# A change to a kernel

A Trainium2 kernel in raw Bass. Each change is traced through the code before it is run; then its result is given, and at the end why.

## The inputs

From the reference program:

~~~python
kernel_name = 'mk_prb_d1_jaxref_r4_d640e3'
~~~

The reference program's inputs, by name, type and shape:

~~~text
L0_attn_hidden_states: float32 [16, 512, 256]
L0_attn_up_w: float32 [512, 256]
L0_attn_gate_w: float32 [512, 256]
L0_attn_conv_w: float32 [512, 4]
L0_attn_conv_b: float32 [512]
L0_attn_q_w: float32 [64, 512]
L0_attn_k_w: float32 [64, 512]
L0_attn_g_w: float32 [64, 512]
L0_attn_g_b: float32 [64]
L0_attn_tau_w: float32 [64, 512]
L0_attn_tau_b: float32 [64]
L0_attn_ig_w1: float32 [16, 512]
L0_attn_ig_w2: float32 [512, 16]
L0_attn_ig_b2: float32 [512]
L0_attn_residual_weight: float32 [512]
L0_attn_norm_weight: float32 [512]
L0_attn_down_w: float32 [256, 512]
L0_ffn_w1_w: float32 [1024, 256]
L0_ffn_w1_s: float32 [1024]
L0_ffn_w2_w: float32 [1024, 256]
L0_ffn_w2_s: float32 [1024]
L0_ffn_h1_w: float32 [1024, 1024]
L0_ffn_h1_s: float32 [1024]
L0_ffn_h2_w: float32 [1024, 1024]
L0_ffn_h2_s: float32 [1024]
L0_ffn_w3_w: float32 [256, 1024]
L0_ffn_w3_s: float32 [256]
~~~

## The kernel

This version passes the check below. Parts that the changes do not touch are left out, as marked.

~~~python
from contextlib import ExitStack
import concourse.bass as bass
import numpy as np
from concourse import mybir
F32 = mybir.dt.float32
F32R = mybir.dt.float32r
ALU = mybir.AluOpType
ACT = mybir.ActivationFunctionType
P = 128
B, T, H = 16, 512, 256
DI, K, R, W = 512, 64, 16, 4
F = 1024
CH = 128
NC = 2
N = CH * NC
HALVES = T // N
# ... lines 17 to 22 stand in the diff
SLOTS = 8
LOG_DEG = 10
CHUNKS = (["up"] + [f"w1{k}" for k in range(2)] + [f"w2{k}" for k in range(2)] + ["gate", "proj", "comb"]
# ... lines 26 to 28 left out
COMB = CHUNKS.index("comb")
# ... lines 30 to 32 left out
def log1p_ratio():
    e = (np.cos(np.pi * (np.arange(400) + 0.5) / 400) + 1) / 2
    c = np.polynomial.Chebyshev.fit(e, np.log1p(e) / e, LOG_DEG, domain=[0, 1])
    return [float(x) for x in c.convert(kind=np.polynomial.Polynomial).coef]
class Signal:
    def __init__(self, sem, per_half, primed=0):
        self.sem, self.n, self.primed = sem, per_half, primed
    def at(self, half, k=None):
        seq, place = half
        k = self.n if k is None else k
        return seq * (HALVES * self.n) + (place * self.n + k + self.primed)
class SeqSignal:
    def __init__(self, sem, per_seq):
        self.sem, self.n = sem, per_seq
    def at(self, seq, k=None):
        return seq * self.n + (self.n if k is None else k)
def layer_program(nc, x, stage_w, ig1t, ig2t, convw, convb, projb, resw, normw, s1, s2, sh1, sh2, s3, ident,
                  masks, out):
    ctx = ExitStack()
    with ctx:
        def sb(name, shape, dt=F32):
            return ctx.enter_context(nc.sbuf_tensor(name, shape, dt))
        def sig(name, per_half, primed=0):
            return Signal(ctx.enter_context(nc.semaphore(name)), per_half, primed)
        def seq_sig(name, per_seq):
            return SeqSignal(ctx.enter_context(nc.semaphore(name)), per_seq)
        def sem(name):
            return ctx.enter_context(nc.semaphore(name))
# ... lines 61 to 70 left out
        whi = sb("whi", [P, len(SPLIT), STAGE], F32R)
        wlo = sb("wlo", [P, len(SPLIT), STAGE], F32R)
# ... lines 73 to 80 left out
        resw_s = sb("resw_s", [P, DB])
        normw_s = sb("normw_s", [P, DB])
        s1_s, s2_s = sb("s1_s", [P, FB]), sb("s2_s", [P, FB])
# ... lines 84 to 92 stand in the diff
        inexact_sum = sb("inexact_sum", [P, 1])
        general = sb("general", [1, 1], mybir.dt.int32)
        xin = sb("xin", [P, HALVES, NC, H])
# ... lines 96 to 98 left out
        hid1_place = next_place()
        hid1h, hid1l = sb("hid1h", [P, FB, N], F32R), sb("hid1l", [P, FB, N], F32R)
        stage_more = at_same_place("stage_more", [P, 2, STAGE], F32, hid1_place)
# ... lines 102 to 108 stand in the diff
        shift = sb("shift", [P, DB, N])
        lie_off(7)
        parth, partl = sb("parth", [P, DB, N], F32R), sb("partl", [P, DB, N], F32R)
# ... lines 112 to 122 stand in the diff
        att = sb("att", [P, NC, CH])
        atth, attl = sb("atth", [P, 2, CH], F32R), sb("attl", [P, 2, CH], F32R)
        stateh, statel = sb("stateh", [P, DI], F32R), sb("statel", [P, DI], F32R)
        kdq = sb("kdq", [P, N], F32R)
        kd, qhl = kdq[:].rearrange("p (c a k) -> p c a k", c=NC, a=2), kdq[:]
        state_low, state = mixed[0:K, 0:DI], mixed[0:K, DI:2 * DI]
        stats = sb("stats", [P, NC, 6])
        mv = sb("mv", [P, NC, 2])
# ... lines 131 to 157 stand in the diff
        gelu1_d, hid1_hi, gelu2_d, hid2_hi = sig("gelu1_d", FB), sig("hid1_hi", 4), sig("gelu2_d", FB), sig("hid2_hi", 4)
        sq_d, xg_hi, ln_hi = sig("sq_d", 1), sig("xg_hi", 1), sig("ln_hi", 1, 1)
        conv_d, l1_d, hid0_lo, shift_lo = sig("conv_d", DB * (W - 1)), sig("l1_d", FB), sig("hid0_lo", 4), sig("shift_lo", 1)
        z_lo = sig("z_lo", 1)
# ... lines 162 to 172 stand in the diff
        msq_d, fin_d, stat_d, var_d, xn_d, ln_lo = (sig("msq_d", 1, 1), sig("fin_d", 5, 5), sig("stat_d", 3, 3),
                                                    sig("var_d", 1, 1), sig("xn_d", 1, 1), sig("ln_lo", 1, 1))
# ... lines 175 to 196 stand in the diff
        @block.sync
        def _(sp):
            sp.sem_inc(x_out[1], 16)
            for n in range(len(CHUNKS)):
                if n == SLOTS - 1:
# ... lines 202 to 204 left out
                if n >= SLOTS:
                    sp.wait_ge(prep_act, n - SLOTS + 1)
                    sp.wait_ge(prep_dve, n - SLOTS + 1)
                sp.dma_start(stage_slot(n), stage_w[n]).then_inc(stage_in[n % SLOTS], 16)
            def load_weights(me, i):
# ... lines 210 to 213 left out
                else:
                    used, m_used = LOADS[i - 2]
                    mm = {"w1": l1_mm, "h1": h1_mm, "h2": h2_mm}[used]
                    sp.wait_ge(mm.sem, mm.at(me, m_used + 1))
                if name == "w3":
                    src, dst = stage_w[CHUNKS.index(f"w3{m}")], stream[:, i % 2, :]
                else:
                    first, n = CHUNKS.index(name + "0"), 4 if name == "w1" else FB
# ... lines 222 to 253 left out
        def _(pool):
# ... lines 255 to 257 left out
            pool.memset(later_k[:], 1.0).then_inc(prep_pool, 1)
            pool.wait_ge(prep_pool, 1)
            def normalise(me):
                pool.wait_ge(var_d.sem, var_d.at(me))
# ... lines 262 to 267 stand in the diff
                    normalise(me)
                pool.wait_ge(msq_d.sem, msq_d.at(me))
# ... lines 270 to 277 left out
        def _(pe):
            def wide(o, pairs, start=True, stop=True):
                for i, (a, b) in enumerate(pairs):
                    mm = pe.matmul(o, a, b, start=start and i == 0, stop=stop and i == len(pairs) - 1)
# ... lines 282 to 321 left out
            for h in range(HB):
                for d in range(DB):
                    mm = pe.matmul(ab[0][:, h * R:(h + 1) * R], stage_slot(COMB)[:, d * H + h * P:d * H + (h + 1) * P],
                                   ig1w[:, d, :], start=(d == 0), stop=(d == DB - 1))
            mm.then_inc(prep_pe, 1)
            def ln_transpose(me, first=False):
# ... lines 328 to 330 left out
                for h in range(HB):
                    for c in range(NC):
                        mm = pe.transpose(ab[2][:, h * N + c * CH:h * N + (c + 1) * CH], xn[:, c, h * P:(h + 1) * P], ident_s[:])
# ... lines 334 to 337 left out
            def half(seq, p, last, exact):
# ... lines 339 to 342 left out
                pairs = []
# ... lines 344 to 354 left out
                def layer1(m):
# ... lines 356 to 362 left out
                    for j, w in enumerate(("w1", "w2")):
                        pairs = []
# ... lines 365 to 367 left out
                        mm = wide(fb[m % 4][:, j * N:(j + 1) * N], pairs)
                    mm.then_inc(l1_mm.sem, 1)
                def gate(b):
# ... lines 371 to 374 left out
                    for m in (2 * b, 2 * b + 1):
                        pairs = []
                        for k in range(HB):
                            pairs += three(*split_w("gate", k, m * P, (m + 1) * P, DI), xh[:, k, :], xl[:, k, :])
                        mm = wide(ab[2 + b][:, (m % 2) * N:(m % 2 + 1) * N], pairs)
# ... lines 380 to 394 left out
                for c in range(NC):
                    pe.wait_ge(x_ev.sem, x_ev.at(me))
                    for d in range(DB):
                        mm = pe.transpose(ab[c][:, d * P:(d + 1) * P], xbuf[:, d, W - 1 + c * CH:W - 1 + (c + 1) * CH], ident_s[:])
# ... lines 399 to 403 left out
                for j in range(2):
                    pairs = []
# ... lines 406 to 408 left out
                    mm = wide(ab[2][:, j * N:(j + 1) * N], pairs)
                mm.then_inc(pr_mm.sem, 1)
                def hidden_first(name, ih, il, done, in_hi, in_lo):
                    for m in range(2):
                        loaded(exact, me, name, m)
                    for k in range(FB):
# ... lines 415 to 417 left out
                        for m in range(2):
                            wb = ffn_weight(exact, name, k, m)
                            mm = wide(fb[0][:, m * N:(m + 1) * N], [(wb, a) for a in parts(exact, ih[:, k, :], il[:, k, :])],
                                      start=(k == 0 and m == 0), stop=(k == FB - 1 and m == 1))
                            if k == FB - 1:
                                mm.then_inc(done.sem, 1)
                def hidden(name, b, ih, il, done):
                    for m in (2 * b, 2 * b + 1):
                        loaded(exact, me, name, m)
                        for k in range(FB):
                            wb = ffn_weight(exact, name, k, m)
                            mm = wide(fb[b][:, (m % 2) * N:(m % 2 + 1) * N],
                                      [(wb, a) for a in parts(exact, ih[:, k, :], il[:, k, :])], start=(k == 0), stop=(k == FB - 1))
                        mm.then_inc(done.sem, 1)
                for b in range(4):
                    pe.wait_ge(l1_d.sem, l1_d.at(me, b + 5))
                    if b == 0:
                        hidden_first("h1", hid0h, hid0l, h1_mm, hid0_hi, hid0_lo)
                    else:
# ... lines 437 to 454 stand in the diff
                    pe.wait_ge(kd_lo.sem, kd_lo.at(seq))
# ... lines 456 to 461 stand in the diff
                        pe.matmul(ab[3][rows(0), :], kd[:, c, 0, :], vl[:, c, :], start=False, stop=False)
                    pe.matmul(ab[3][:], hi_lo[1], vh[:, 1, :], start=False, stop=True).then_inc(su_mm.sem, 1)
                def outputs():
                    pe.wait_ge(vhi_d.sem, vhi_d.at(me))
                    pe.wait_ge(vlo_d.sem, vlo_d.at(me))
# ... lines 467 to 472 stand in the diff
                        pe.wait_ge(st_lo.sem, st_lo.at(seq))
                        pe.wait_ge(q_lo.sem, q_lo.at(seq))
                    for d in range(DB):
                        o = ab[d // 2][:, (d % 2) * N:(d % 2 + 1) * N]
                        cols = slice(d * P, (d + 1) * P)
                        first = [(vh[:, 0, cols], atth[:]), (vh[:, 0, cols], attl[:]), (vl[:, 0, cols], atth[:])]
                        if p == 1:
                            first += [(stateh[:, cols], qhl), (statel[:, cols], qhl)]
                        wide(o, first, stop=False)
                        mm = pe.matmul(o[:, CH:N], v[:, 1, cols], att[:, 1, :], start=False, stop=True)
                        if d % 2 == 1:
                            mm.then_inc(ot_mm.sem, 1)
# ... lines 485 to 496 left out
                for k in range(FB):
# ... lines 498 to 505 left out
                    for c in range(NC):
                        t = slice(c * CH, (c + 1) * CH)
                        mm = wide(fb[2 * c][:, 0:H], [(a, wb) for a in parts(exact, hid0h[:, k, t], hid0l[:, k, t])],
# ... lines 509 to 514 left out
                for c in range(NC):
                    t = slice(c * CH, (c + 1) * CH)
                    pairs = []
# ... lines 518 to 520 left out
                    mm = wide(ab[3][:, c * H:(c + 1) * H], pairs)
# ... lines 522 to 524 left out
                for c in range(NC):
                    mm = pe.matmul(fb[1][:, c:c + 1], sqsum[:, c * CH:(c + 1) * CH], ones[:, 0:1], start=True, stop=True)
# ... lines 527 to 543 left out
        def _(act):
# ... lines 545 to 549 left out
            for n, name in enumerate(CHUNKS):
# ... lines 551 to 558 left out
                if name == "down":
                    for d in range(DB):
                        mul = act.activation(whi[:, SPLIT[name], d * H:(d + 1) * H], stage_slot(n)[:, d * H:(d + 1) * H], ACT.Copy,
                                             scale=normw_s[:, d:d + 1])
# ... lines 563 to 567 left out
            def half(seq, p, last):
                me, prev = (seq, p), (seq, p - 1)
                act.preload_act_table_set("silu_and_others")
                for b in range(2):
# ... lines 572 to 576 left out
                    for d in (2 * b, 2 * b + 1):
                        act.activation(shift[:, d, :], xbuf[:, d, 0:N], ACT.Identity, bias=convb_s[:, d:d + 1],
                                       scale=convw_s[:, d, 0:1]).then_inc(tap0.sem, 1)
# ... lines 580 to 621 left out
                for c in range(NC):
                    act.activation(t3[rows(c), :], ab[2][K:P, N + c * CH:N + (c + 1) * CH], ACT.Tanh, bias=projb_half[K:P, :],
                                   scale=0.5).then_inc(qk_ev.sem, 1)
                act.preload_act_table_set("natural_log_exp_and_others")
                act.wait_ge(gs.sem, gs.at(me, G_ABS))
                act.activation(t4, t4, ACT.Exp).then_inc(exp_d.sem, 1)
                act.activation(t5, t1, ACT.Exp, scale=-1.0).then_inc(exp_d.sem, 1)
                for c in range(NC):
                    act.activation(k_s[rows(c), :], ab[2][K:P, c * CH:(c + 1) * CH], ACT.Copy).then_inc(qk_ev.sem, 1)
                for c in range(NC):
                    act.activation(q_s[rows(c), :], ab[2][0:K, c * CH:(c + 1) * CH], ACT.Copy, scale=0.5 * K ** -0.5).then_inc(qk_ev.sem, 1)
                act.wait_ge(v_d.sem, v_d.at(me))
                used = NC if p == 0 else 1
                act.activation(vh[:, 0:used, :], v[:, 0:used, :], ACT.Copy).then_inc(vhi_d.sem, 1)
                act.wait_ge(gs.sem, gs.at(me, G_POLY + 4))
                act.activation(t5, t5, ACT.Ln).then_inc(ln_d.sem, 1)
                act.wait_ge(gs.sem, gs.at(me, G_POLY + 9))
                act.activation(t2, t2, ACT.Exp).then_inc(it_d.sem, 1)
                act.wait_ge(gs.sem, gs.at(me, G_POLY + 10))
                act.activation(t1, bsum, ACT.Exp, scale=-1.0).then_inc(dec_d.sem, 1)
                act.activation(t5, bsum, ACT.Exp, bias=nbt[:]).then_inc(dec_d.sem, 1)
                if p == 0:
# ... lines 644 to 653 stand in the diff
                    if free is not None:
                        act.wait_ge(*free)
                    for j in range(2):
                        act.activation(raw[:, b % 2, j, :], fb[b][:, j * N:(j + 1) * N], ACT.Gelu,
                                       scale=scales[:, 2 * b + j:2 * b + j + 1]).then_inc(done.sem, 1)
                    act.wait_ge(done.sem, done.at(me, 2 * b + 2))
                    high(raw[:, b % 2, :, :], dst, b, done_hi)
                for b in range(4):
                    lo = (hid0_lo, b + 3) if b < 2 else (hid1_lo, b - 1)
                    gelu(h1_mm, sh1_s, hid1h, b, gelu1_d, hid1_hi, (lo[0].sem, lo[0].at(me, lo[1])))
                if p == 1:
                    act.wait_ge(qs_d.sem, qs_d.at(seq))
                    act.activation(qhl[rows(0), :].rearrange("p (c t) -> p c t", c=NC), qs, ACT.Copy).then_inc(q_hi.sem, 1)
                act.wait_ge(rkn_d.sem, rkn_d.at(me))
                act.activation(atth[:, 1, :], ab[3][:, 0:CH], ACT.Copy, scale=rkn[:, 0:1]).then_inc(cross_hi.sem, 1)
                if p == 0:
                    for c in range(NC):
                        act.activation(kd[:, c, 0, :], ab[2][:, c * K:(c + 1) * K], ACT.Copy, scale=rkn[:, c:c + 1]).then_inc(kd_hi.sem, 1)
                for b in range(4):
                    lo = (hid1_lo, b + 3) if b < 2 else (hid2_lo, b - 1)
                    if b == 3:
                        act.wait_ge(xg_d.sem, xg_d.at(me))
                        act.activation(parth[:], sgate[:], ACT.Copy).then_inc(xg_hi.sem, 1)
# ... lines 677 to 683 stand in the diff
                if not (last and p == HALVES - 1):
                    ln_high(me)
                act.activation(sq[:], sgate[:], ACT.Square).then_inc(sq_d.sem, 1)
                if p == 0:
                    act.wait_ge(st_sum.sem, st_sum.at(seq))
                    act.activation(stateh[rows(0), :], state, ACT.Copy)
                    act.activation(stateh[rows(1), :], state, ACT.Copy).then_inc(st_hi.sem, 1)
# ... lines 691 to 697 left out
        def _(dve):
# ... lines 699 to 701 left out
            def low(dst, src, hi):
                return dve.tensor_tensor(dst, src, hi.bitcast(F32), ALU.subtract)
# ... lines 704 to 713 left out
            def variances(me):
# ... lines 715 to 718 left out
                dve.tensor_scalar(varp[:], mv[:, :, 1], EPS, None, ALU.add).then_inc(var_d.sem, 1)
            def normalise(me):
# ... lines 721 to 723 left out
                for c in range(NC):
                    ts = dve.tensor_scalar(xn[:, c, :], xin[:, nxt, c, :], mv[:, c, 0:1], rstd[:, c:c + 1], ALU.subtract, ALU.mult)
                ts.then_inc(xn_d.sem, 1)
            def ln_low(me):
                dve.wait_ge(ln_hi.sem, ln_hi.at(me))
                low(xntl[:], ab[2][:].rearrange("p (h t) -> p h t", h=HB), xnth[:]).then_inc(ln_lo.sem, 1)
            flags = hid0l[:].rearrange("p (a f) t -> p a (f t)", a=2)
            for n, name in enumerate(CHUNKS):
                if name == "comb":
# ... lines 733 to 741 stand in the diff
                        dve.tensor_scalar(zs[t, :], xbuf[t, 0, 0:N], float(part != 1), None, ALU.add)
                    dve.tensor_copy(ig2s[:].rearrange("p (a t) -> p a t", a=2), xbuf[0:ZK, 0:2, 0:N]).then_inc(ig2_d, 1)
# ... lines 744 to 748 left out
                    low(ig2s[2 * Z:ZK, :], ig2raw[:], ig2s[0:R + 1, :])
                    dve.tensor_scalar(projb_half[:], projb_s[:], 0.5, None, ALU.mult)
                    low(combl[:], ab[0][:, 0:HB * R].rearrange("p (h r) -> p h r", h=HB), combh[:]).then_inc(prep_dve, 1)
# ... lines 752 to 760 left out
                dve.wait_ge(stage_in[n % SLOTS], 16 * (n // SLOTS + 1))
                dve.wait_ge(prep_act, n + 1)
                if name in SPLIT:
# ... lines 764 to 769 left out
                    else:
                        low(wlo[:, SPLIT[name], :], stage_slot(n), whi[:, SPLIT[name], :]).then_inc(prep_dve, 1)
# ... lines 772 to 780 left out
            def half(seq, p, last):
# ... lines 782 to 819 left out
                def done(ins):
                    step[0] += 1
                    ins.then_inc(gs.sem, 1)
# ... lines 823 to 841 left out
                dve.wait_ge(exp_d.sem, exp_d.at(me, 1))
# ... lines 843 to 855 left out
                dve.wait_ge(exp_d.sem, exp_d.at(me, 2))
                done(dve.tensor_tensor(t5, bsum, t5, ALU.mult))
                done(dve.tensor_tensor(t4, bsum, t4, ALU.mult))
                need(step[0])
                done(dve.tensor_tensor(bsum, t4, t1, ALU.add))
                done(dve.tensor_tensor(t5, t5, t1, ALU.add))
                dve.wait_ge(qk_ev.sem, qk_ev.at(me, NC))
                done(dve.tensor_scalar(t3, t3, 1.0, 0.5, ALU.add, ALU.mult))
                need(step[0])
                done(dve.tensor_tensor(t1, bsum, t3, ALU.mult))
                dve.wait_ge(ln_d.sem, ln_d.at(me))
                done(dve.tensor_tensor(t2, t5, t2, ALU.add))
                need(G_POLY + 6)
                done(dve.tensor_tensor_scan(bsum, ones[:], t1, 0.0, ALU.mult, ALU.add))
# ... lines 870 to 929 stand in the diff
                if p == 1:
                    dve.wait_ge(q_hi.sem, q_hi.at(seq))
                    low(qhl[rows(1), :].rearrange("p (c t) -> p c t", c=NC), qs,
                        qhl[rows(0), :].rearrange("p (c t) -> p c t", c=NC)).then_inc(q_lo.sem, 1)
                dve.wait_ge(cross_hi.sem, cross_hi.at(me))
                dve.scalar_tensor_tensor(attl[:, 1, :], ab[3][:, 0:CH], rkn[:, 0:1], atth[:, 1, :].bitcast(F32), ALU.mult,
                                         ALU.subtract).then_inc(cross_lo.sem, 1)
                if p == 0:
                    dve.wait_ge(kd_hi.sem, kd_hi.at(seq))
# ... lines 939 to 952 stand in the diff
                def outputs(b):
                    dve.wait_ge(ot_mm.sem, ot_mm.at(me, b + 1))
                    for d in (2 * b, 2 * b + 1):
                        o = dve.scalar_tensor_tensor(shift[:, d, :], shift[:, d, :], resw_s[:, d:d + 1], ab[b][:, (d % 2) * N:(d % 2 + 1) * N],
                                                     ALU.mult, ALU.add)
                    o.then_inc(o_d.sem, 1)
                hidden_low(hid0l, hid0h, 0, hid2_hi, hid2_lo)
# ... lines 960 to 962 left out
                hidden_low(hid0l, hid0h, 1, hid2_hi, hid2_lo)
# ... lines 964 to 966 left out
                dve.tensor_tensor(sgate[:], sgate[:], shift[:], ALU.mult).then_inc(xg_d.sem, 1)
                hidden_low(hid0l, hid0h, 2, hid2_hi, hid2_lo)
                if p == 0:
                    dve.wait_ge(st_copy.sem, st_copy.at(seq))
                    dve.tensor_tensor(state, ab[3][rows(0), :], state_low, ALU.add).then_inc(st_sum.sem, 1)
                dve.wait_ge(xg_hi.sem, xg_hi.at(me))
                low(partl[:], sgate[:], parth[:]).then_inc(xg_lo.sem, 1)
# ... lines 974 to 977 left out
                dve.tensor_reduce(sqsum, sq.rearrange("p d t -> p t d"), mybir.AxisListType.X, ALU.add).then_inc(sqsum_d.sem, 1)
                dve.wait_ge(w3_mm.sem, w3_mm.at(me))
                for c in range(NC):
                    dve.tensor_tensor(ffn[:, c, :], fb[2 * c][:, 0:H], s3_s[:], ALU.mult).then_inc(fin_d.sem, 1)
                dve.wait_ge(fin_d.sem, fin_d.at(me, 2))
                dve.tensor_tensor(xin[:, p, :, :], xin[:, p, :, :], ffn[:], ALU.add).then_inc(fin_d.sem, 1)
# ... lines 984 to 999 left out
def kernel(**inputs):
# ... lines 1001 to 1005 left out
    def blocks(w):
# ... lines 1007 to 1020 left out
    masks = _np.zeros((P, LEVELS, UP), _np.float32)
    for i in range(LEVELS):
        m = CH >> (i + 1)
        upper = token[token // m % 2 == 1]
# ... lines 1025 to 1045 left out
        args.append(nc.dram_tensor(name, v.shape, _mybir.dt.from_np(v.dtype), kind="ExternalInput").ap())
# ... lines 1047 to 1051 left out
~~~

## The check

Each version is built for the chip and then run in the instruction-level simulator with its race detector on. The run must end, and the outputs must be finite and agree with the reference within bounds. A version can fail by a data race, a semaphore race, a deadlock, NaN or inf, wrong values, a read of memory that it has not written, or a refusal by the build. The simulator fills memory that was never written with NaN and refuses most reads of bytes that still belong to an earlier tile.

## Change 1, to the kernel above

~~~diff
--- before.py
+++ after.py
@@ -17,6 +17,8 @@
 HB, DB, FB = H // P, DI // P, F // P
 LEVELS = 7
 UP = CH // 2
+MOVING = 3 * CH // 2
+STEP = (32, 8, 2)
 EPS = 1e-5
 KEPS2 = 1e-24
 STAGE = 1024
@@ -84,9 +86,10 @@
         sh1_s, sh2_s = sb("sh1_s", [P, FB]), sb("sh2_s", [P, FB])
         s3_s = sb("s3_s", [P, H])
         ident_s = sb("ident_s", [P, P])
-        masks_s = sb("masks_s", [P, LEVELS, UP])
+        pair_mask = sb("pair_mask", [P, UP])
+        in_block = [sb(f"in_block{m}", [P, CH // m]) for m in (2, 8, 32)]
+        sub_block = [sb(f"sub_block{m}", [P, 4]) for m in (2, 8)]
         ones = sb("ones", [P, CH])
-        pair_ones = sb("pair_ones", [P, NC])
         minus_half = sb("minus_half", [P, NC])
         stream = at_same_place("stream", [P, 2, STAGE], F32, wwhole_place)
         inexact = sb("inexact", [P, len(WHOLE)])
@@ -102,7 +105,7 @@
         ig2raw = at_same_place("ig2raw", [R + 1, DI], F32, hid1_place + 4 * FB * N)
         mixed = sb("mixed", [P, 4 * N])
         silu1 = mixed[:].rearrange("p (a t) -> p a t", a=4)
-        mprod = mixed[:, 0:NC * LEVELS * UP].rearrange("p (c l u) -> p c l u", c=NC, l=LEVELS)
+        mprod = mixed[:, 0:NC * UP].rearrange("p (c u) -> p c u", c=NC)
         ffn = mixed[:, 0:NC * H].rearrange("p (c h) -> p c h", c=NC)
         raw = sb("raw", [P, 2, 2, N])
         xbuf = sb("xbuf", [P, DB, W - 1 + N])
@@ -112,11 +115,14 @@
         sgate = sb("sgate", [P, DB, N])
         zs = sb("zs", [ZK, N], F32R)
         v = sb("v", [P, NC, DI])
-        small = sb("small", [P, 8, CH])
+        small = sb("small", [P, UP + 8 * CH])
         work = sb("work", [P, DB * N + NC * H + N])
         tanhv = work[:, 0:NC * DI].rearrange("p (c d) -> p c d", c=NC)
-        lev = work[:, 0:LEVELS * CH].rearrange("p (l t) -> p l t", l=LEVELS)
-        levq = work[:, LEVELS * CH:LEVELS * (CH + UP)].rearrange("p (l t) -> p l t", l=LEVELS)
+        lev_k = [work[:, i * CH:(i + 1) * CH] for i in range(3)]
+        lev_q = [work[:, 3 * CH + 2 * MOVING + UP:4 * CH + 2 * MOVING + UP],
+                 work[:, 3 * CH:3 * CH + MOVING], work[:, 3 * CH + MOVING:3 * CH + 2 * MOVING]]
+        lev_1 = work[:, 3 * CH + 2 * MOVING:3 * CH + 2 * MOVING + UP]
+        near = work[:, CH:3 * CH + 2 * MOVING + UP]
         sq = work[:, 0:DB * N].rearrange("p (d t) -> p d t", d=DB)
         xn = work[:, DB * N:DB * N + NC * H].rearrange("p (c h) -> p c h", c=NC)
         sqsum = work[:, DB * N + NC * H:]
@@ -131,27 +137,31 @@
         varp, rstd = sb("varp", [P, NC]), sb("rstd", [P, NC])
         ssk, rkn = sb("ssk", [P, NC]), sb("rkn", [P, NC])
         msq, rms = sb("msq", [P, NC]), sb("rms", [P, NC])
-        nbt, later_k, earlier_q = sb("nbt", [P, 1]), sb("later_k", [P, 1]), sb("earlier_q", [P, 1])
-        qk_sum = sb("qk_sum", [P, NC])
+        later_k, earlier_q = sb("later_k", [P, 1]), sb("earlier_q", [P, 1])
+        k_sq, nb = sb("k_sq", [P, CH]), sb("nb", [P, 4])
         fb = [ctx.enter_context(nc.psum_tensor(f"fb{i}", [P, 512], F32)) for i in range(4)]
-        ab = [ctx.enter_context(nc.psum_tensor(f"ab{i}", [P, 512], F32)) for i in range(4)]
+        abx = ctx.enter_context(nc.psum_tensor("ab", [P, 4, 512], F32))
+        ab = [abx[:, i, :] for i in range(4)]
+        lev_out = [abx[:, 0:2, 0:CH], abx[:, 2:4, CH:CH + MOVING], abx[:, 0:2, CH:CH + MOVING]]
+        pair_out = abx[:, 0:2, CH + MOVING:]
         const_in = sem("const_in")
         stage_in = [sem(f"stage_in{i}") for i in range(SLOTS)]
         prep_act, prep_dve, prep_pe, prep_pool = sem("prep_act"), sem("prep_dve"), sem("prep_pe"), sem("prep_pool")
         flag_pe, flag_dve, ig2_d = sem("flag_pe"), sem("flag_dve"), sem("ig2_d")
+        block_d = sem("block_d")
         stream_in = [sem(f"stream_in{i}") for i in range(2)]
         x_in = [sem(f"x_in{i}") for i in range(HALVES)]
         x_out = [sem(f"x_out{i}") for i in range(HALVES)]
         up_mm, z_mm, l1_mm, gate_mm = sig("up_mm", 2), sig("z_mm", 1), sig("l1_mm", FB), sig("gate_mm", 2)
         xt_mm, ig_mm, pr_mm, dg_mm = sig("xt_mm", NC), sig("ig_mm", NC), sig("pr_mm", 1), sig("dg_mm", 1)
-        lv_mm, ot_mm = sig("lv_mm", 1), sig("ot_mm", 2)
+        lv_mm, ot_mm, sq_mm = sig("lv_mm", 1), sig("ot_mm", 2), sig("sq_mm", 1)
         kt_mm, su_mm = seq_sig("kt_mm", 1), seq_sig("su_mm", 1)
         h1_mm, h2_mm, dn_mm = sig("h1_mm", FB), sig("h2_mm", FB), sig("dn_mm", 1)
         rs_mm, ln_mm, w3_mm = sig("rs_mm", 1), sig("ln_mm", 1, 1), sig("w3_mm", 1, 1)
         x_ev, z_ev, tap0, silu_d = sig("x_ev", 2), sig("z_ev", 2), sig("tap0", DB), sig("silu_d", FB)
         hid0_hi, gate_ev, shift_d, shift_hi = sig("hid0_hi", 4), sig("gate_ev", 2), sig("shift_d", 1), sig("shift_hi", 1)
-        tanh_d, qk_ev, exp_d, ln_d, it_d = sig("tanh_d", NC), sig("qk_ev", 4 * NC), sig("exp_d", 2), sig("ln_d", 1), sig("it_d", 1)
-        lev_d, dec_d = sig("lev_d", 1), sig("dec_d", 3)
+        tanh_d, qk_ev, exp_d, ln_d, it_d = sig("tanh_d", NC), sig("qk_ev", 3 * NC), sig("exp_d", 2), sig("ln_d", 1), sig("it_d", 1)
+        lev_d, dec_d, far_d, att_sc = sig("lev_d", 1), sig("dec_d", 3), sig("far_d", 6), sig("att_sc", 1)
         vhi_d, cross_hi, att_hi = sig("vhi_d", 1), sig("cross_hi", 1), sig("att_hi", 1)
         kd_hi, st_hi, q_hi = seq_sig("kd_hi", NC), seq_sig("st_hi", 1), seq_sig("q_hi", 1)
         st_copy, st_sum = seq_sig("st_copy", 1), seq_sig("st_sum", 1)
@@ -162,11 +172,12 @@
         halo_d = sig("halo_d", 1, 1)
         v_d, gs = sig("v_d", NC), sig("gs", LOG_DEG + 16 + 2 * (NC - 1))
         levarg_d, levq_d, levk_d = sig("levarg_d", 1), sig("levq_d", 1), sig("levk_d", 1)
-        kx_d, qd_d, score_d = sig("kx_d", 1), sig("qd_d", 1), sig("score_d", 1)
+        kx_d, qd_d, score_d = sig("kx_d", 1), sig("qd_d", 1), seq_sig("score_d", 1)
         vlo_d, cross_lo, att_lo = sig("vlo_d", 1), sig("cross_lo", 1), sig("att_lo", 1)
         kd_lo, st_lo = seq_sig("kd_lo", NC), seq_sig("st_lo", 1)
         qs_d, q_lo = seq_sig("qs_d", 1), seq_sig("q_lo", 1)
-        ss_d, att_d, mask_d = sig("ss_d", 1), sig("att_d", LEVELS + 2), sig("mask_d", NC)
+        ss_d, att_d, mask_d = sig("ss_d", 1), sig("att_d", 11), sig("mask_d", 1)
+        sq_k, ksq_d = sig("sq_k", 1), sig("ksq_d", 1)
         o_d, xg_d, xg_lo = sig("o_d", 2, 2), sig("xg_d", 1), sig("xg_lo", 1)
         sqsum_d = sig("sqsum_d", 1)
         hid1_lo, hid2_lo = sig("hid1_lo", 4), sig("hid2_lo", 4)
@@ -175,22 +186,26 @@
         rkn_d, rms_d, rstd_d = sig("rkn_d", 1), sig("rms_d", 1), sig("rstd_d", 1, 1)
         G_ABS = 2 * NC + 1
         G_POLY = G_ABS + LOG_DEG + 2
-        q_s, k_s, bsum, t1, t2, t3, t4, t5 = (small[:, i, :] for i in range(8))
+        q_s, k_s, bsum, t1, t2, t3, t4, t5 = (small[:, UP + i * CH:UP + (i + 1) * CH] for i in range(8))
+        pair_q, kg = small[:, 0:UP + CH], t4
+        nbt = nb[:, 3:4]
         e2, odd = att[:, 0, :], att[:, 1, :]
-        qk = att[:, 0, :]
         vh, vl = (t[:].rearrange("p d t -> p (d t)").rearrange("p (c d) -> p c d", c=NC) for t in (parth, partl))
         CONSTS = [(ig1w, ig1t), (ig2raw, ig2t), (convw_s, convw), (convb_s, convb), (projb_s, projb), (resw_s, resw),
                   (normw_s, normw), (s1_s, s1), (s2_s, s2), (sh1_s, sh1), (sh2_s, sh2), (s3_s, s3), (ident_s, ident),
-                  (masks_s, masks)]
+                  (pair_mask, masks[:, LEVELS - 1, :])]
         def stage_slot(n):
             return (sgate[:].rearrange("p d t -> p (d t)"), shift[:].rearrange("p d t -> p (d t)"),
                     v[:].rearrange("p c d -> p (c d)"), raw[:].rearrange("p a b t -> p (a b t)"), stage_more[:, 0, :], stage_more[:, 1, :],
-                    mixed[:], small[:].rearrange("p a t -> p (a t)"))[n % SLOTS]
+                    mixed[:], small[:, 0:STAGE])[n % SLOTS]
         def rows(c):
             return slice(c * K, (c + 1) * K)
-        kx, qs = bsum[rows(1), :], small[rows(0), 4:6, :]
-        def levels(ap, m):
-            return ap.rearrange("p (b u r) -> p b u r", u=2, r=m)
+        kx, qs = t3[rows(1), :], small[rows(0), UP + 4 * CH:UP + 6 * CH].rearrange("p (c t) -> p c t", c=NC)
+        def later(ap, m, r):
+            return ap.rearrange("p (s t) -> p s t", t=4 * m)[:, :, (r + 1) * m:]
+        def streamed(ap, m, r):
+            first, n = (0, 3, 5)[r] * CH // 4, (3 - r) * CH // 4
+            return ap[..., first:first + n].rearrange("p (s t) -> p s t" if len(ap.shape) == 2 else "p c (s t) -> p c s t", t=(3 - r) * m)
         def rounds(engine):
             return nc.Fori(0, B - 1, engines=[engine.engine], hint_back_edge=True)
         block = ctx.enter_context(nc.Block())
@@ -262,6 +277,8 @@
                 pool.tensor_tensor(rstd[:], varp[:], minus_half[:], ALU.pow).then_inc(rstd_d.sem, 1)
             def half(seq, p, last):
                 me = (seq, p)
+                pool.wait_ge(qk_ev.sem, qk_ev.at(me, 2 * NC))
+                pool.tensor_tensor(k_sq[:], k_s, k_s, ALU.mult).then_inc(ksq_d.sem, 1)
                 pool.wait_ge(ss_d.sem, ss_d.at(me))
                 pool.tensor_tensor(rkn[:], ssk[:], minus_half[:], ALU.pow).then_inc(rkn_d.sem, 1)
                 if not (last and p == HALVES - 1):
@@ -437,18 +454,23 @@
                         hidden("h1", b, hid0h, hid0l, h1_mm)
                 pe.wait_ge(qk_ev.sem, qk_ev.at(me))
                 pe.wait_ge(tanh_d.sem, tanh_d.at(me, 2))
-                pe.wait_ge(score_d.sem, score_d.at(me))
                 if p == 0:
+                    pe.wait_ge(score_d.sem, score_d.at(seq))
                     pe.transpose(ab[2][:, 0:P], t5, ident_s[:]).then_inc(kt_mm.sem, 1)
-                pe.matmul(ab[3][:, N:N + NC], t4, pair_ones[:], start=True, stop=True)
-                pe.matmul(ab[3][:, N + NC:N + 2 * NC], qk, pair_ones[:], start=True, stop=True)
+                pe.wait_ge(ksq_d.sem, ksq_d.at(me))
+                pe.transpose(ab[2][:, CH + MOVING:2 * CH + MOVING], k_sq[:], ident_s[:]).then_inc(sq_mm.sem, 1)
+                pe.wait_ge(kx_d.sem, kx_d.at(me))
+                pe.wait_ge(qd_d.sem, qd_d.at(me))
                 pe.matmul(ab[3][:, 0:CH], kx, t1[rows(1), :], start=True, stop=True).then_inc(dg_mm.sem, 1)
                 pe.wait_ge(v_d.sem, v_d.at(me))
                 pe.wait_ge(levq_d.sem, levq_d.at(me))
                 pe.wait_ge(levk_d.sem, levk_d.at(me))
-                for i in range(LEVELS):
+                pe.wait_ge(far_d.sem, far_d.at(me))
+                for c in range(NC):
+                    pe.matmul(pair_out[:, c, :], kg[rows(c), :], pair_q[rows(c), :], start=True, stop=True)
+                for i in (2, 1, 0):
                     for c in range(NC):
-                        mm = pe.matmul(ab[c][:, i * UP:(i + 1) * UP], lev[rows(c), i, :], levq[rows(c), i, :], start=True, stop=True)
+                        mm = pe.matmul(lev_out[i][:, c, :], lev_k[i][rows(c), :], lev_q[i][rows(c), :], start=True, stop=True)
                 mm.then_inc(lv_mm.sem, 1)
                 def state_update():
                     pe.wait_ge(kd_hi.sem, kd_hi.at(seq))
@@ -456,6 +478,7 @@
                     pe.wait_ge(vhi_d.sem, vhi_d.at(me))
                     pe.wait_ge(vlo_d.sem, vlo_d.at(me))
                     pe.wait_ge(cross_lo.sem, cross_lo.at(me))
+                    pe.wait_ge(att_d.sem, att_d.at(me, 9))
                     hi_lo = [kd[:, c, :, :].rearrange("p a k -> p (a k)") for c in range(NC)]
                     pe.matmul(ab[3][:], hi_lo[0], vh[:, 0, :], start=True, stop=False)
                     for c in range(NC):
@@ -467,6 +490,7 @@
                     pe.wait_ge(mask_d.sem, mask_d.at(me))
                     pe.wait_ge(cross_lo.sem, cross_lo.at(me))
                     pe.wait_ge(att_d.sem, att_d.at(me))
+                    pe.wait_ge(att_sc.sem, att_sc.at(me))
                     pe.wait_ge(att_hi.sem, att_hi.at(me))
                     pe.wait_ge(att_lo.sem, att_lo.at(me))
                     if p == 1:
@@ -644,10 +668,14 @@
                     act.activation(later_k[rows(0), :], nbt[rows(1), :], ACT.Exp).then_inc(dec_d.sem, 1)
                 else:
                     act.activation(earlier_q[rows(1), :], nbt[rows(0), :], ACT.Exp).then_inc(dec_d.sem, 1)
-                for c in range(NC):
-                    act.activation(t4[rows(c), :], ab[2][K:P, c * CH:(c + 1) * CH], ACT.Square).then_inc(qk_ev.sem, 1)
+                act.activation(lev_k[0][:, 0:64], bsum[:, 0:64], ACT.Exp, bias=nb[:, 1:2]).then_inc(far_d.sem, 1)
+                act.activation(lev_k[0][:, 64:96], bsum[:, 64:96], ACT.Exp, bias=nb[:, 2:3]).then_inc(far_d.sem, 1)
+                act.activation(lev_k[0][:, 96:CH], bsum[:, 0:32], ACT.Exp, bias=nb[:, 0:1]).then_inc(far_d.sem, 1)
+                act.activation(lev_q[0][:, 0:32], bsum[:, 32:64], ACT.Exp, bias=bsum[:, 31:32], scale=-1.0).then_inc(far_d.sem, 1)
+                act.activation(lev_q[0][:, 32:96], bsum[:, 64:CH], ACT.Exp, bias=bsum[:, 63:64], scale=-1.0).then_inc(far_d.sem, 1)
+                act.activation(lev_q[0][:, 96:CH], bsum[:, 96:CH], ACT.Exp, bias=bsum[:, 95:96], scale=-1.0).then_inc(far_d.sem, 1)
                 act.wait_ge(levarg_d.sem, levarg_d.at(me))
-                act.activation(lev[:], lev[:], ACT.Exp, scale=-1.0).then_inc(lev_d.sem, 1)
+                act.activation(near, near, ACT.Exp, scale=-1.0).then_inc(lev_d.sem, 1)
                 act.preload_act_table_set("gelu_and_others")
                 def gelu(mm, scales, dst, b, done, done_hi, free):
                     act.wait_ge(mm.sem, mm.at(me, 2 * b + 2))
@@ -677,7 +705,8 @@
                     gelu(h2_mm, sh2_s, hid0h, b, gelu2_d, hid2_hi, (lo[0].sem, lo[0].at(me, lo[1])))
                     if b == 0:
                         act.wait_ge(att_d.sem, att_d.at(me))
-                        act.activation(atth[:, 0, :], att[:, 0, :], ACT.Copy).then_inc(att_hi.sem, 1)
+                        act.activation(att[:, 1, :], att[:, 1, :], ACT.Copy, scale=rkn[:, 1:2]).then_inc(att_sc.sem, 1)
+                        act.activation(atth[:, 0, :], att[:, 0, :], ACT.Copy, scale=rkn[:, 0:1]).then_inc(att_hi.sem, 1)
                     if b == 2 and p == 0:
                         act.wait_ge(su_mm.sem, su_mm.at(seq))
                         act.activation(state_low, ab[3][rows(1), :], ACT.Copy).then_inc(st_copy.sem, 1)
@@ -733,9 +762,12 @@
                     dve.wait_ge(const_in, 16 * len(CONSTS))
                     dve.wait_ge(prep_pe, 1)
                     dve.wait_ge(prep_act, n + 1)
-                    for c in range(NC):
-                        for col in range(NC):
-                            dve.memset(pair_ones[rows(c), col:col + 1], float(c == col))
+                    for blocks, m in zip(in_block, (2, 8, 32)):
+                        red = dve.tensor_reduce(blocks[:], ident_s[:].rearrange("p (g r) -> p g r", r=m), mybir.AxisListType.X, ALU.add)
+                    red.then_inc(block_d, 1)
+                    dve.wait_ge(block_d, 1)
+                    for i in range(2):
+                        dve.tensor_reduce(sub_block[i][:], in_block[i][:].rearrange("p (s r) -> p r s", r=4), mybir.AxisListType.X, ALU.add)
                     dve.wait_ge(prep_pool, 4)
                     for part in range(3):
                         t = slice(Z * part, min(Z * (part + 1), ZK))
@@ -870,60 +902,92 @@
                 need(G_POLY + 7)
                 done(dve.tensor_tensor(t2, t2, t3, ALU.mult))
                 need(G_POLY + 8)
-                done(dve.tensor_scalar(nbt[:], bsum[:, CH - 1:CH], -1.0, None, ALU.mult))
-                for i in range(LEVELS):
-                    m = CH >> (i + 1)
-                    bl, ll = levels(bsum, m), levels(lev[:, i, :], m)
-                    mid = bl[:, :, 0, m - 1:m].to_broadcast([P, CH // (2 * m), m])
-                    dve.tensor_tensor(ll[:, :, 0, :], mid, bl[:, :, 0, :], ALU.subtract)
-                    arg = dve.tensor_tensor(ll[:, :, 1, :], bl[:, :, 1, :], mid, ALU.subtract)
-                arg.then_inc(levarg_d.sem, 1)
+                done(dve.tensor_scalar(nb[:], bsum[:, 31:CH:32], -1.0, None, ALU.mult))
+                for i in (1, 2):
+                    m = STEP[i]
+                    b, s = bsum.rearrange("p (g r) -> p g r", r=m), CH // (4 * m)
+                    dve.tensor_tensor(lev_k[i].rearrange("p (g r) -> p g r", r=m), b[:, :, m - 1:m].to_broadcast([P, CH // m, m]), b, ALU.subtract)
+                    for r in range(3):
+                        end = later(bsum, m, r - 1)[:, :, m - 1:m].to_broadcast([P, s, (3 - r) * m])
+                        dve.tensor_tensor(streamed(lev_q[i], m, r), later(bsum, m, r), end, ALU.subtract)
+                two = bsum.rearrange("p (u two) -> p u two", two=2)
+                dve.tensor_tensor(lev_1, two[:, :, 1], two[:, :, 0], ALU.subtract).then_inc(levarg_d.sem, 1)
                 dve.wait_ge(it_d.sem, it_d.at(me))
-                dve.wait_ge(qk_ev.sem, qk_ev.at(me, 3 * NC))
-                done(dve.tensor_tensor(k_s, k_s, t2, ALU.mult))
+                dve.wait_ge(qk_ev.sem, qk_ev.at(me))
+                done(dve.tensor_tensor(kg, k_s, t2, ALU.mult))
                 need(step[0])
                 assert step[0] == gs.n
                 dve.wait_ge(dec_d.sem, dec_d.at(me))
-                dve.tensor_tensor(kx, k_s[rows(0), :], t5[rows(0), :], ALU.mult).then_inc(kx_d.sem, 1)
+                dve.tensor_tensor(kx, kg[rows(0), :], t5[rows(0), :], ALU.mult).then_inc(kx_d.sem, 1)
                 dve.tensor_tensor(t1, q_s, t1, ALU.mult).then_inc(qd_d.sem, 1)
                 if p == 0:
-                    dve.tensor_tensor(qk, q_s, k_s, ALU.mult)
                     dve.wait_ge(kx_d.sem, kx_d.at(me))
-                    dve.scalar_tensor_tensor(t5, k_s, later_k[:], t5, ALU.mult, ALU.mult).then_inc(score_d.sem, 1)
-                else:
-                    dve.tensor_tensor(qk, q_s, k_s, ALU.mult).then_inc(score_d.sem, 1)
+                    dve.scalar_tensor_tensor(t5, kg, later_k[:], t5, ALU.mult, ALU.mult).then_inc(score_d.sem, 1)
+                dve.wait_ge(far_d.sem, far_d.at(me))
+                dve.tensor_tensor(lev_k[0][:, 0:96], lev_k[0][:, 0:96], kg[:, 0:96], ALU.mult)
+                dve.tensor_tensor(lev_k[0][:, 96:CH], lev_k[0][:, 96:CH], kg[:, 0:32], ALU.mult)
+                dve.tensor_tensor(lev_q[0][:, 0:96], lev_q[0][:, 0:96], q_s[:, 32:CH], ALU.mult)
+                dve.tensor_tensor(lev_q[0][:, 96:CH], lev_q[0][:, 96:CH], q_s[:, 96:CH], ALU.mult)
                 dve.wait_ge(lev_d.sem, lev_d.at(me))
-                for i in range(LEVELS):
-                    m = CH >> (i + 1)
-                    lq = dve.tensor_tensor(levq[:, i, :].rearrange("p (b r) -> p b r", r=m), levels(lev[:, i, :], m)[:, :, 1, :],
-                                           levels(q_s, m)[:, :, 1, :], ALU.mult)
-                lq.then_inc(levq_d.sem, 1)
-                dve.wait_ge(levq_d.sem, levq_d.at(me))
-                dve.tensor_tensor(lev[:], lev[:], k_s.unsqueeze(1).to_broadcast([P, LEVELS, CH]), ALU.mult).then_inc(levk_d.sem, 1)
+                for i in (1, 2):
+                    for r in range(3):
+                        dve.tensor_tensor(streamed(lev_q[i], STEP[i], r), streamed(lev_q[i], STEP[i], r), later(q_s, STEP[i], r), ALU.mult)
+                dve.tensor_tensor(pair_q[:, 0:UP], lev_1, q_s.rearrange("p (u two) -> p u two", two=2)[:, :, 1], ALU.mult).then_inc(levq_d.sem, 1)
+                both = work[:, CH:3 * CH].rearrange("p (l t) -> p l t", l=2)
+                dve.tensor_tensor(both, both, kg.unsqueeze(1).to_broadcast([P, 2, CH]), ALU.mult).then_inc(levk_d.sem, 1)
                 def hidden_low(dst, hi, b, done_hi, done_lo):
                     dve.wait_ge(done_hi.sem, done_hi.at(me, b + 1))
                     low(dst[:, 2 * b:2 * b + 2, :], raw[:, b % 2, :, :], hi[:, 2 * b:2 * b + 2, :]).then_inc(done_lo.sem, 1)
-                def masked(c):
+                merged = [0]
+                def merge(ins):
+                    merged[0] += 1
+                    ins.then_inc(att_d.sem, 1)
+                def merge_before():
+                    dve.wait_ge(att_d.sem, att_d.at(me, merged[0]))
+                def pairs():
                     dve.wait_ge(lv_mm.sem, lv_mm.at(me))
-                    dve.scalar_tensor_tensor(mprod[:, c, :, :].rearrange("p l u -> p (l u)"), ab[c][:, 0:LEVELS * UP], rkn[:, c:c + 1],
-                                             masks_s[:].rearrange("p l u -> p (l u)"), ALU.mult, ALU.mult).then_inc(mask_d.sem, 1)
+                    dve.tensor_tensor(mprod, pair_out[:, :, 0:UP], pair_mask[:].unsqueeze(1).to_broadcast([P, NC, UP]),
+                                      ALU.mult).then_inc(mask_d.sem, 1)
+                    merge(dve.tensor_tensor(att[:], pair_out[:, :, UP:], ident_s[:].unsqueeze(1).to_broadcast([P, NC, CH]), ALU.mult))
+                    dve.wait_ge(mask_d.sem, mask_d.at(me))
+                    merge_before()
+                    odd_t = att[:].rearrange("p c (u two) -> p c u two", two=2)[:, :, :, 1]
+                    merge(dve.tensor_tensor(odd_t, odd_t, mprod, ALU.add))
+                def fours(i, r):
+                    m = STEP[i]
+                    merge_before()
+                    upper = att[:].rearrange("p c (s t) -> p c s t", t=4 * m)[:, :, :, (r + 1) * m:]
+                    merge(dve.scalar_tensor_tensor(upper, streamed(lev_out[i], m, r), sub_block[2 - i][:, r:r + 1],
+                                                   upper, ALU.mult, ALU.add))
+                def within(i):
+                    m = 4 * STEP[i]
+                    merge_before()
+                    a = att[:].rearrange("p c (g r) -> p c g r", r=m)
+                    blocks = in_block[3 - i][:].unsqueeze(1).unsqueeze(3).to_broadcast([P, NC, CH // m, m])
+                    merge(dve.tensor_tensor(a, a, blocks, ALU.mult))
+                def thirty_twos():
+                    merge_before()
+                    dve.tensor_copy(att[0:32, :, 32:64], lev_out[0][96:128, :, 0:32])
+                    dve.tensor_copy(att[0:64, :, 64:128], lev_out[0][0:64, :, 32:96])
+                    merge(dve.tensor_copy(att[64:96, :, 96:128], lev_out[0][64:96, :, 96:128]))
                 hidden_low(hid1l, hid1h, 0, hid1_hi, hid1_lo)
                 if p == 1:
                     dve.wait_ge(qd_d.sem, qd_d.at(me))
                     dve.tensor_scalar(qs[:, 0, :], t1[rows(0), :], 1.0, None, ALU.mult)
                     dve.tensor_scalar(qs[:, 1, :], t1[rows(1), :], earlier_q[rows(1), :], None, ALU.mult).then_inc(qs_d.sem, 1)
                 hidden_low(hid1l, hid1h, 1, hid1_hi, hid1_lo)
-                dve.wait_ge(dg_mm.sem, dg_mm.at(me))
-                dve.tensor_copy(qk_sum[:], ab[3][:, N + NC:N + 2 * NC])
-                dve.tensor_scalar(ssk[:], ab[3][:, N:N + NC], KEPS2, None, ALU.max).then_inc(ss_d.sem, 1)
+                dve.wait_ge(sq_mm.sem, sq_mm.at(me))
+                dve.wait_ge(lv_mm.sem, lv_mm.at(me))
+                dve.tensor_reduce(ssk[:], ab[2][:, CH + MOVING:2 * CH + MOVING].rearrange("p (c k) -> p c k", c=NC), mybir.AxisListType.X,
+                                  ALU.add).then_inc(sq_k.sem, 1)
+                dve.wait_ge(sq_k.sem, sq_k.at(me))
+                dve.tensor_scalar(ssk[:], ssk[:], KEPS2, None, ALU.max).then_inc(ss_d.sem, 1)
                 hidden_low(hid1l, hid1h, 2, hid1_hi, hid1_lo)
-                dve.wait_ge(ss_d.sem, ss_d.at(me))
+                hidden_low(hid1l, hid1h, 3, hid1_hi, hid1_lo)
+                pairs()
+                for r in range(3):
+                    fours(2, r)
                 dve.wait_ge(rkn_d.sem, rkn_d.at(me))
-                for c in range(NC):
-                    dve.tensor_scalar(att[:, c, :], ident_s[:], rkn[:, c:c + 1], qk_sum[:, c:c + 1], ALU.mult, ALU.mult).then_inc(att_d.sem, 1)
-                hidden_low(hid1l, hid1h, 3, hid1_hi, hid1_lo)
-                masked(0)
-                masked(1)
                 dve.wait_ge(vhi_d.sem, vhi_d.at(me))
                 used = NC if p == 0 else 1
                 low(vl[:, 0:used, :], v[:, 0:used, :], vh[:, 0:used, :]).then_inc(vlo_d.sem, 1)
@@ -939,14 +1003,15 @@
                     for c in range(NC):
                         dve.scalar_tensor_tensor(kd[:, c, 1, :], ab[2][:, c * K:(c + 1) * K], rkn[:, c:c + 1], kd[:, c, 0, :].bitcast(F32),
                                                  ALU.mult, ALU.subtract).then_inc(kd_lo.sem, 1)
-                dve.wait_ge(mask_d.sem, mask_d.at(me))
-                for i in range(LEVELS):
-                    m = CH >> (i + 1)
-                    dve.wait_ge(att_d.sem, att_d.at(me, NC + i))
-                    upper = att[:].rearrange("p c (b u r) -> p c b u r", u=2, r=m)[:, :, :, 1, :]
-                    dve.tensor_tensor(upper, upper, mprod[:, :, i, :].rearrange("p c (b r) -> p c b r", r=m), ALU.add).then_inc(att_d.sem, 1)
+                within(2)
+                for r in range(3):
+                    fours(1, r)
+                within(1)
+                thirty_twos()
+                assert merged[0] == att_d.n
                 dve.wait_ge(att_hi.sem, att_hi.at(me))
-                low(attl[:, 0, :], att[:, 0, :], atth[:, 0, :]).then_inc(att_lo.sem, 1)
+                dve.scalar_tensor_tensor(attl[:, 0, :], att[:, 0, :], rkn[:, 0:1], atth[:, 0, :].bitcast(F32), ALU.mult,
+                                         ALU.subtract).then_inc(att_lo.sem, 1)
                 if not (last and p == HALVES - 1):
                     statistics(me)
                     dve.wait_ge(stat_d.sem, stat_d.at(me, 2))
~~~

### Trace

1. Hunks in order.
 - Constants: `MOVING` = 192, `STEP` = (32, 8, 2).
 - SBUF: `masks_s` and `pair_ones` leave; `pair_mask`, `in_block`, `sub_block` enter.
 - `mprod` shrinks to 128 columns of `mixed`. `small` becomes 1088 columns. `work` is re-cut into `lev_k`, `lev_q`, `lev_1`, `near`.
 - `nb` and `k_sq` are new. The four `ab` tensors become slices of one `abx`, with `lev_out` and `pair_out` on top.
 - Semaphores: `block_d`, `sq_mm`, `far_d`, `att_sc`, `sq_k`, `ksq_d` are new; `qk_ev` is 6, `att_d` 11, `mask_d` 1, and `score_d` is per sequence.
 - Views: `pair_q`, `kg` = t4, `kx` in t3, `qs` re-indexed, `later`, `streamed`.
 - GpSimd squares k. PE has a new transpose and new level matmuls. ScalarE has six far Exps and scales `att`. VectorE has new factors and a merge chain.

2. Layout of `work` (1792 columns): `lev_k` 0:128, 128:256, 256:384; `lev_q[1]` 384:576; `lev_q[2]` 576:768; `lev_1` 768:832; `lev_q[0]` 832:960; `near` 128:832. Is every byte of `near` written before the in-place Exp? `streamed` starts at 0, 96, 160 with lengths 96, 64, 32, which sums to 192, so both `lev_q` are full; `lev_k[1]`, `lev_k[2]` and `lev_1` are written whole before `levarg_d`. ScalarE's far writes at 0:128 and 832:960 are disjoint from it.
 Do the far writes hit a live `tanhv` (0:1024)? ScalarE passed `act.wait_ge(v_d.sem, v_d.at(me))` before `vh`, so that use has ended.

3. PSUM layout. Banks ab[0] and ab[1] hold `lev_out[0]` 0:128, `lev_out[2]` 128:320 and `pair_out` 320:512. ab[2] holds the t5 transpose 0:128, `lev_out[1]` 128:320 and the k_sq transpose 320:448. ab[3] holds dg 0:128 and `lev_out[1]` 128:320. Nothing overlaps. Each matmul is a complete group, so a later start, which by the Trainium skill's PSUM page clears bits and not data, harms no earlier result.
 The same page warns of two row tiles writing one bank. With `rows(c)`, c=0 writes ab[0] or ab[2] and c=1 writes ab[1] or ab[3]; dg uses `kx` on rows(1) and writes ab[3]. No bank receives both 64-row tiles.

4. Two engines in one bank. The ssk reduce reads ab[2] while PE might write `lev_out[1]`? `dve.wait_ge(lv_mm.sem, lv_mm.at(me))` stands before it, and `lv_mm` is on the last level matmul. ScalarE reads ab[3] and ab[2] only after `rkn_d`, which follows `ss_d`, so after that reduce. VectorE reads ab[0:2] in `pairs` and `fours(2)` meanwhile. Its cross read waits `cross_hi`, and `fours(1)`, reading ab[2:4], comes after the `cross_hi` wait and for p=0 the `kd_hi` wait. `state_update` overwrites ab[3] after `att_d.at(me, 9)`; the count is pairs 2, fours 5, within 6, fours 9, so the ab[3] reads are over. `thirty_twos` then reads ab[0:2], which `outputs` overwrites only after all 11.

5. Key squares. GpSimd waits `qk_ev.at(me, 4)`. ScalarE's increments go t3, t3, k, k, q, q, so 4 covers k. The transpose gives [token, (c k)], and the reduce over k gives ssk[token, c], followed by `sq_k` before the in-place max. Overwriting k_sq next half needs the old transpose over: the next `qk_ev` follows a later PE projection, and PE completes in order. `KEPS2` is kept.

6. Aliases. `kg` overwrites t4 after bsum was formed from it and `need` passed. `kx` overwrites t3 rows(1) after the last t3 multiply, which `it_d` follows; `qs` uses t2 and t3 on rows(0) only. `bsum` is no longer destroyed by `kx`, which the far Exps need. `nb[:, 3]` is -bsum[127], so `nbt` keeps its meaning; ScalarE's wait on `G_POLY + 10` covers `nb`. The number of `done` calls is unchanged.

7. Far values. Keys 0:64 hold exp(b-b63) against queries 64:128; keys 64:96 use b95 against 96:128; slot 96:128 holds keys 0:32 with b31 against queries 32:64. Query columns are 0:32, 32:96, 96:128. The three copies read rows 96:128 × 0:32, rows 0:64 × 32:96, rows 64:96 × 96:128, and land at key and query positions that match. All exponents are at most 0 for a growing bsum, so nothing overflows.

8. Near merge, m=2, first trip r=0: `upper` is queries 2..7 of each 8, `streamed` is [P, 2, 16, 6], and `sub_block[0][:, 0]` keeps keys whose 2-group index is 0 mod 4. Middle r=1: queries 4..7. Last r=2: queries 6..7. Keys in other 8-blocks leave finite junk; `within(2)` multiplies by `in_block[1]` (m=8) and clears it. Then m=8 fills 32-blocks with `sub_block[1]`, `within(1)` uses `in_block[2]` (m=32), and `thirty_twos` assigns the rest. Diagonal and odd pairs come first from `pair_out`; `pair_mask` is the m=1 level. The lower triangle ends zero. Total 11 = `att_d.n`, each in-place step guarded by `merge_before`.

9. Scaling. `atth[:, 0]` and `attl[:, 0]` apply rkn[:, 0] per key; `att[:, 1]` is scaled in place with rkn[:, 1] and PE waits `att_sc`. ScalarE's write touches `att[:, 1]`, VectorE's low part reads `att[:, 0]`: disjoint.

10. Deadlock? VectorE stalls at `lv_mm` after two `hidden_low`. PE's level matmuls come after all h1 matmuls and need `levq_d`, `levk_d` and `far_d`, issued earlier by VectorE and ScalarE. ScalarE's h1 gelu b=3 needs `hid1_lo` 2, which is issued before the stall. Its h2 b=0 waits `att_d`, whose chain needs only `rkn_d`, `vhi_d`, `cross_hi`, `kd_hi`, all earlier on ScalarE or GpSimd. No cycle.

11. Operand legality. `fours` is a `scalar_tensor_tensor` with a PSUM input, one SBUF tensor and a [P, 1] scalar, all starting at partition 0: one PSUM tensor input, as required. Written shapes have three free dims. `att` has c stride 128 = 16·8, so c and s fold; the PSUM side has s and t contiguous. Each operand is therefore a two-dim pattern at heart. The Trainium skill does not state this instruction's dim limit, so some doubt stays. Partition-shifting copies have one tensor input. Net space falls (448 mask columns leave, about 290 enter).

12. Preparation: `in_block` from `ident_s` follows the `const_in` wait, and `sub_block` follows `block_d`. Both are written before any half. Unmarked VectorE writes precede later increments on the same in-order queue.

13. No fault is found. The riskiest new access is PE's overwrite of ab[3] in `state_update` against `fours(1)`, closed by `pe.wait_ge(att_d.sem, att_d.at(me, 9))`. The residual doubt is the build's view of the `fours` patterns. The forecast is a pass.

Verdict before the run: it passes the check (chance of passing: 77 in 100).

### Result

The version passed the check. It also gave the right result on a Trainium2 chip.

## Why change 1 passed

A near version failed with a data race:

~~~text
PsumBankConflict: PSUM bank conflict (core 0): DVE READ(ab) and the earlier PE WRITE(ab) both use PSUM bank 6, partitions 0-31, and nothing orders them: the earlier instruction is PE instruction #587 and engine DVE is only synchronized with PE instructions through #586.
Prior Instruction I-1245 :  PE Matmult wait:S[far_d]>=R[PE_tmp_1228] out=[dt.float32@ab_set+1152:[[2048, 128], [1, 192]]] in=[dt.float32@small_set:[[1088, 64], [1, 192]], dt.float32@small_set+832:[[1088, 64], [1, 128]]] start_tensor_calc=True stop_tensor_calc=True tile_size=(64, 128) tile_position=(0, 0) 
[cut]
~~~

From that version to this one (the hunks that bear on the fault; 4 others are left out):

~~~diff
--- before.py
+++ after.py
@@ -143,4 +143,6 @@
         abx = ctx.enter_context(nc.psum_tensor("ab", [P, 4, 512], F32))
         ab = [abx[:, i, :] for i in range(4)]
+        lev_out = [abx[:, 0:2, 0:CH], abx[:, 2:4, CH:CH + MOVING], abx[:, 0:2, CH:CH + MOVING]]
+        pair_out = abx[:, 0:2, CH + MOVING:]
         const_in = sem("const_in")
         stage_in = [sem(f"stage_in{i}") for i in range(SLOTS)]
@@ -466,9 +468,8 @@
                 pe.wait_ge(far_d.sem, far_d.at(me))
                 for c in range(NC):
-                    pe.matmul(ab[2 + c][:, CH:CH + MOVING], kg[rows(c), :], pair_q[rows(c), :], start=True, stop=True)
+                    pe.matmul(pair_out[:, c, :], kg[rows(c), :], pair_q[rows(c), :], start=True, stop=True)
                 for i in (2, 1, 0):
-                    first, n = (0, CH, CH + MOVING)[i], (CH, MOVING, MOVING)[i]
                     for c in range(NC):
-                        mm = pe.matmul(ab[c][:, first:first + n], lev_k[i][rows(c), :], lev_q[i][rows(c), :], start=True, stop=True)
+                        mm = pe.matmul(lev_out[i][:, c, :], lev_k[i][rows(c), :], lev_q[i][rows(c), :], start=True, stop=True)
                 mm.then_inc(lv_mm.sem, 1)
                 def state_update():
@@ -977,6 +977,6 @@
                     dve.tensor_scalar(qs[:, 1, :], t1[rows(1), :], earlier_q[rows(1), :], None, ALU.mult).then_inc(qs_d.sem, 1)
                 hidden_low(hid1l, hid1h, 1, hid1_hi, hid1_lo)
-                dve.wait_ge(dg_mm.sem, dg_mm.at(me))
                 dve.wait_ge(sq_mm.sem, sq_mm.at(me))
+                dve.wait_ge(lv_mm.sem, lv_mm.at(me))
                 dve.tensor_reduce(ssk[:], ab[2][:, CH + MOVING:2 * CH + MOVING].rearrange("p (c k) -> p c k", c=NC), mybir.AxisListType.X,
                                   ALU.add).then_inc(sq_k.sem, 1)
~~~

VectorE's key-norm reduce was the easiest place to break: it reads ab[2] columns 320:448 while PE still has work for that bank. PE transposes `k_sq` there, then runs dg, the pair matmuls and the level matmuls, and `lev_out[1]` puts its c=0 result in ab[2] columns 128:320. The columns are disjoint but the bank is shared. `sq_mm` is raised before those matmuls, so it does not cover them. `dve.wait_ge(lv_mm.sem, lv_mm.at(me))` does, because `lv_mm` is raised by the last level matmul.

The near version waited on `dg_mm` and `sq_mm` only, and its pair matmul wrote `ab[2 + c][:, CH:CH + MOVING]`. The message shows that write: `ab_set+1152` is 2·512 + 128, with 192 columns. Bank 6 is likely ab[2], after four `fb` banks and two `ab` banks. VectorE was synchronized through #586, likely dg, the matmul just ahead of the pair. The reading instruction is not named; it is likely the ssk `tensor_reduce`.

This version moves the pair to ab[0] and ab[1] but puts `lev_out[1]` in ab[2], so the `lv_mm` wait is still what protects the read. The rule is in the message, and the Trainium skill's PSUM page agrees: two engines in one bank and quadrant collide even at disjoint columns.

The trace in hindsight. Step 4 decided it, by closing the ssk reduce with the `lv_mm` wait.

Step 4, "only after `rkn_d`": false for ab[2] and for ab[3]. ScalarE reads ab[2] earlier for t3, `k_s` and `q_s`, and `pe.wait_ge(qk_ev.sem, qk_ev.at(me))` orders those reads; it reads ab[3] earlier for `sgate` and `tanhv`, and PE's waits on `gate_ev` and `tanh_d` order those.

Step 10, "needs only `rkn_d`, `vhi_d`, `cross_hi`, `kd_hi`": false. The chain also passes `lv_mm`, `sq_mm`, the `hid1_hi` waits and, for p=1, `qd_d` and `q_hi`. No cycle results.

Step 11, "about 290 enter": false. 64 + 84 + 8 + 128 + 4 is 288, and `small` grows by 64, so 352 enter; 453 leave counting `pair_ones`, `nbt` and `qk_sum`.

The pass settles the open doubt over the `fours` operand patterns.

To carry over. When matmul results are repacked so that several share a PSUM bank, check that a VectorE read of one result waits for the last matmul PE writes to that bank ahead of the next handover, not merely for the matmul that made the columns read.
